# A change to a kernel

A Trainium2 kernel in raw Bass. Each change is traced through the code before it is run; then its result is given, and at the end why.

## The inputs

From the reference program:

~~~python
kernel_name = 'mk_gnn_resnorm_d2_gnn_r8_a479c0'
~~~

The reference program's inputs, by name, type and shape:

~~~text
x: float32 [1024, 768]
src: int32 [16384]
dst: int32 [16384]
L0_gnn_W1: float32 [768, 6144]
L0_gnn_a_src1: float32 [8, 768]
L0_gnn_a_dst1: float32 [8, 768]
L0_gnn_b1: float32 [6144]
L0_gnn_W2: float32 [6144, 768]
L0_gnn_a_src2: float32 [1, 768]
L0_gnn_a_dst2: float32 [1, 768]
L0_gnn_b2: float32 [768]
L1_gnn_W1: float32 [768, 768]
L1_gnn_b1: float32 [768]
L1_gnn_W2: float32 [768, 768]
L1_gnn_b2: float32 [768]
~~~

## The kernel

This version passes the check below. Parts that the changes do not touch are left out, as marked.

~~~python
import concourse.bass as bass
from concourse import mybir
from contextlib import ExitStack
F32 = mybir.dt.float32
F32R = mybir.dt.float32r
BF16 = mybir.dt.bfloat16
F16 = mybir.dt.float16
I16 = mybir.dt.int16
I32 = mybir.dt.int32
ALU = mybir.AluOpType
ACT = mybir.ActivationFunctionType
AX = mybir.AxisListType
P = 128
N = 1024
NB = N // P
D = 768
FB = D // P
HC = D // 2
H = 8
# ... lines 20 to 22 left out
HNB = HALF // P
# ... lines 24 to 31 left out
def split_products(nc, out, stationary, moving, first, last, grouped=True):
# ... lines 33 to 36 left out
def gnn_resnorm(nc, x, src, dst, gat_w1, gat_a_src1, gat_a_dst1, gat_b1, gat_w2, gat_a_src2, gat_a_dst2, gat_b2,
# ... lines 38 to 40 left out
    def sem(name):
        held.append(nc.alloc_semaphore(name=f"{name}_{stage[0]}"))
        return held[-1]
# ... lines 44 to 48 left out
    with ctx:
        place = [SBUF_FROM]
        def sb(name, shape, dt, at=place):
            size = 2 if dt in (BF16, F16, I16) else 4
            for n in shape[1:]:
                size *= n
            t = nc.alloc_sbuf_tensor_at(name, shape, dt, offset=at[0])
            at[0] += -(-size // 32) * 32
            assert at[0] <= SBUF_TO, (name, at[0])
            return t
        countT = sb("countT", [P, NB, N], I16)
        ident = sb("ident", [P, P], F32)
        ones = sb("ones", [P, P], F32)
# ... lines 62 to 67 left out
        many_i = sb("many_i", [1, 8], I32)
        dinv = sb("dinv", [P, NB], F32)
# ... lines 70 to 74 left out
        banks = [ctx.enter_context(nc.psum_tensor(f"bank{i}", [P, 512], F32)) for i in range(8)]
        logits_d = nc.dram_tensor("logits_scratch", [2 * H, N], F32, kind="Internal").ap()
        expo_d = nc.dram_tensor("expo_scratch", [2 * HNB, P], F32, kind="Internal").ap()
        dinv_d = nc.dram_tensor("dinv_scratch", [NB, P], F32, kind="Internal").ap()
        mask_d = nc.dram_tensor("mask_scratch", [P, NB * N], BF16, kind="Internal").ap()
        h2_d = nc.dram_tensor("h2_scratch", [N, D], F32, kind="Internal").ap()
        x1_d = nc.dram_tensor("x1_scratch", [N, D], F32, kind="Internal").ap()
# ... lines 82 to 85 left out
        at = [FREE]
# ... lines 87 to 98 left out
def graph_and_logits(nc, sb, sem, FREE, banks, t):
    x, countT, ident, ones, zero_r, xh, xl = t["x"], t["countT"], t["ident"], t["ones"], t["zero_r"], t["xh"], t["xl"]
    src_logit, src_logit02, dst_logit, bias1 = t["src_logit"], t["src_logit02"], t["dst_logit"], t["bias1"]
    dinv, gcn_bias1, many_i, a2_cols = t["dinv"], t["gcn_bias1"], t["many_i"], t["a2_cols"]
    logits_d, dinv_d, mask_d, gat_w1 = t["logits_d"], t["dinv_d"], t["mask_d"], t["gat_w1"]
    at = [FREE]
# ... lines 105 to 114 left out
    logitT = nc.alloc_sbuf_tensor_at("logitT", [2 * H, N], F32, offset=at[0])
    count = [sb(f"count{i}", [P, N], F32, at) for i in range(2)]
    mask = sb("mask", [P, 2, N], BF16, at)
    dinvT = nc.alloc_sbuf_tensor_at("dinvT", [NB, P], F32, offset=at[0])
# ... lines 119 to 138 left out
    many = sb("many", [P, NB + 1], F32, at)
# ... lines 140 to 152 left out
    logitT_full, logitT_done, logit_full, logit_done, logits_out = (sem(n) for n in ("logitT_full", "logitT_done", "logit_full", "logit_done", "logits_out"))
    deg_step, root_done, dinv_done, dinvT_full, dinvT_done, dinv_out = (sem(n) for n in ("deg_step", "root_done", "dinv_done", "dinvT_full", "dinvT_done", "dinv_out"))
    mask_out = [sem(f"mask_out{i}") for i in range(2)]
    many_step, many_full, many_done = sem("many_step"), sem("many_full"), sem("many_done")
# ... lines 157 to 160 left out
    with nc.Block() as block:
        @block.sync
        def _(sp):
# ... lines 164 to 168 left out
                sp.dma_start(small_in[:, i, :], t[name].rearrange("a (k p) -> (a k) p", p=P)).then_inc(small_rows_in, 16)
            sp.dma_start(small_in[:, 2, :], t["gcn_b1"].rearrange("(k p) -> k p", p=P)).then_inc(small_rows_in, 16)
            for h in range(NB + 1):
                if h < H:
                    if h >= 2:
                        sp.wait_ge(v_sum, (h - 1) * 2 * BY_VECTOR)
                        sp.wait_ge(product_sum, (h - 1) * 2 * (FB - BY_VECTOR))
                    for k, name in enumerate(("gat_a_src1", "gat_a_dst1")):
                        sp.dma_start(a_bc[:, h % 2, k, :], t[name][h, :].partition_broadcast(P)).then_inc(a_in[h % 2], 16)
                    sp.dma_start(w[h % 2][:, :, :], gat_w1[:, h * D:(h + 1) * D].rearrange("(f p) c -> p f c", p=P)).then_inc(w_in[h % 2], 16)
                if h >= 1:
                    b = h - 1
                    sp.wait_ge(mask_done, b + 1)
                    sp.dma_start(mask_d[:, b * N:(b + 1) * N], mask[:, b % 2, :]).then_inc(mask_out[b % 2], 16)
            sp.wait_ge(dinvT_done, 1)
            sp.dma_start(dinv_d, dinvT[:, :]).then_inc(dinv_out, 16)
            sp.wait_ge(logitT_done, 2)
            sp.dma_start(logits_d, logitT[:, :]).then_inc(logits_out, 16)
            for i in range(2):
                sp.wait_ge(mask_out[i], 16 * NB // 2)
            sp.wait_ge(dinv_out, 16)
            sp.wait_ge(logits_out, 16)
        @block.gpsimd
        def _(pool):
            nc.gpsimd.memset(ident[:, :], 0.0).then_inc(const_g, 1)
            nc.gpsimd.iota(node_i[:, :], pattern=[[1, N]], base=0, channel_multiplier=0).then_inc(const_g, 1)
            nc.gpsimd.iota(quad_i[:, :], pattern=[[1, ET // 4], [0, 4]], base=0, channel_multiplier=0).then_inc(const_g, 1)
            nc.gpsimd.iota(block_i[:, :], pattern=[[P, NB]], base=0, channel_multiplier=0).then_inc(const_g, 1)
            pool.wait_ge(const_g, 4)
            nc.gpsimd.affine_select(out=ident[:, :], in_=ident[:, :], compare_op=ALU.not_equal, fill=1.0, base=0,
                                    pattern=[[-1, P]], channel_multiplier=1).then_inc(const_g, 1)
            n = 0
# ... lines 201 to 210 left out
        def _(dve):
            nc.vector.memset(zero_b[:, :], 0.0).then_inc(const_v, 1)
            nc.vector.memset(ones[:, :], 1.0).then_inc(const_v, 1)
# ... lines 214 to 219 left out
            nc.vector.tensor_scalar(zero_r[:, :], ones[:, :], 0.0, None, ALU.mult).then_inc(const_v, 1)
# ... lines 221 to 276 left out
                        dve.wait_ge(hot_free[b], q * 4 + (j + 1))
                        nc.vector.tensor_scalar(hot_src[j][:, :], node_h[:, :], edgeT[:, 0, bass.ds(tile, 1)], None, ALU.is_equal)
                        nc.vector.tensor_scalar(hot_dst[j][:, :], node_h[:, b * P:(b + 1) * P], edgeT[:, 1, bass.ds(tile, 1)], None,
                                                ALU.is_equal).then_inc(hot_ready[b], 1)
                beside_block(b)
            nc.vector.tensor_tensor(deg[:, :], deg_parts[:, :, 0], deg_parts[:, :, 1], ALU.add).then_inc(deg_step, 1)
            dve.wait_ge(deg_step, 1)
            nc.vector.tensor_scalar(deg[:, :], deg[:, :], 1.0, None, ALU.add).then_inc(deg_step, 1)
            dve.wait_ge(deg_step, 2)
            nc.vector.tensor_scalar(many[:, 0:NB], deg[:, :], EXACT_COUNT, None, ALU.is_gt).then_inc(many_step, 1)
            dve.wait_ge(many_step, 1)
            nc.vector.tensor_reduce(many[:, NB:NB + 1], many[:, 0:NB], AX.X, ALU.add).then_inc(many_step, 1)
            dve.wait_ge(root_done, 1)
            nc.vector.reciprocal(dinv[:, :], deg[:, :]).then_inc(dinv_done, 1)
            dve.wait_ge(many_full, 1)
            nc.vector.tensor_copy(many_i[0:1, 0:1], banks[5][0:1, 0:1]).then_inc(many_done, 1)
            dve.wait_ge(logit_full, 1)
            nc.vector.tensor_copy(logit[:, :, :], banks[6][:, 0:NB * 2 * H].rearrange("p (b r) -> p b r", b=NB)).then_inc(logit_done, 1)
            dve.wait_ge(logit_done, 1)
            by_head = logit[:, :, :].rearrange("p b (h k) -> p k h b", k=2)
            nc.vector.tensor_copy(src_logit[:, :, :], by_head[:, 0, :, :]).then_inc(logit_done, 1)
            nc.vector.tensor_scalar(src_logit02[:, :, :], by_head[:, 0, :, :], SLOPE, None, ALU.mult).then_inc(logit_done, 1)
            nc.vector.tensor_copy(dst_logit[:, :, :], by_head[:, 1, :, :]).then_inc(logit_done, 1)
        @block.scalar
        def _(act):
            def group_out(g):
                kind, n, i = g
                bank = banks[5 + group[g] % 3]
                act.wait_ge(turned, group[g] + 1)
                if kind == "x":
                    to, frm = xT[:, n // 2, (n % 2) * 512:(n % 2 + 1) * 512], bank[:, :]
                else:
                    to, frm = countT[:, 4 * i:4 * i + 4, n * P:(n + 1) * P], bank[:, :].rearrange("p (s d) -> p s d", s=4)
                nc.scalar.copy(to, frm).then_inc(turned_out, 1)
            def sum_products(h, fs):
                for f in fs:
# ... lines 313 to 318 left out
            nc.scalar.copy(bias1[:, :], banks[4][:, 0:H * FB]).then_inc(cols_done, 1)
            nc.scalar.copy(a2_cols[:, :, :], banks[4][:, 256:256 + 2 * FB].rearrange("p (k c) -> p c k", k=2)).then_inc(cols_done, 1)
            nc.scalar.copy(gcn_bias1[:, :], banks[4][:, 256 + 2 * FB:256 + 3 * FB]).then_inc(cols_done, 1)
            act.wait_ge(x_in, 16)
            for b in range(NB):
                nc.scalar.copy(xh[:, b, :], xr[:, b, :]).then_inc(x_hi, 1)
                sum_products(b, range(BY_VECTOR, BY_VECTOR + 2))
                act.wait_ge(count_full, b + 1)
                if b >= 2:
                    act.wait_ge(turned, group[("count", b - 2, 1)] + 1)
                    act.wait_ge(mask_done, b - 1)
                for i in range(2):
                    nc.scalar.activation(count[b % 2][:, i * 512:(i + 1) * 512], banks[2 * (b % 2) + i][:, :], ACT.Copy,
                                         accum_out=deg_parts[:, b, i:i + 1]).then_inc(count_out, 1)
                for g in order[b]:
                    group_out(g)
                sum_products(b, range(BY_VECTOR + 2, FB))
            act.wait_ge(many_step, 2)
            nc.scalar.activation(deg[:, :], deg[:, :], ACT.Sqrt).then_inc(root_done, 1)
            act.wait_ge(dinvT_full, 1)
            nc.scalar.copy(dinvT[:, :], banks[7][0:NB, 0:P]).then_inc(dinvT_done, 1)
            for i in range(2):
                act.wait_ge(logitT_full, i + 1)
                nc.scalar.copy(logitT[:, i * 512:(i + 1) * 512], banks[i][0:2 * H, :]).then_inc(logitT_done, 1)
        @block.tensor
        def _(pe):
            pe.wait_ge(const_g, 5)
            pe.wait_ge(edge_cast, 1)
            for i in range(2):
                nc.tensor.transpose(banks[5 + i][:, 0:P], edge_f[:, i, :], ident[:, :]).then_inc(edgeT_full, 1)
            pe.wait_ge(span_done, 5)
            nc.tensor.transpose(banks[7][0:NB, 0:P], touch[:, 0, :], ident[:, :]).then_inc(span_full, 1)
            pe.wait_ge(small_rows_in, 64)
            K = H * FB
            nc.tensor.transpose(banks[4][:, 0:K], rows_in[:, :], ident[0:K, 0:K])
            for i in range(3):
                last = nc.tensor.transpose(banks[4][:, 256 + i * FB:256 + (i + 1) * FB], small_in[:, i, :], ident[0:FB, 0:FB])
            last.then_inc(cols_full, 1)
            def turn(g):
                kind, n, i = g
# ... lines 359 to 362 left out
                if kind == "x":
# ... lines 364 to 366 left out
                for j, part in enumerate(parts):
                    last = nc.tensor.transpose(bank[:, j * P:(j + 1) * P], part, ident[:, :])
# ... lines 369 to 371 left out
            for b in range(NB):
# ... lines 373 to 381 left out
                        pe.wait_ge(hot_ready[b], q * 4 + (j + 1))
                        for i in range(2):
                            last = nc.tensor.matmul(pair[i][:, :], hot_dst[j][:, :], hot_src[j][:, i * 512:(i + 1) * 512],
                                                    start=False, stop=False, skip_group_check=True)
                        last.then_inc(hot_free[b], 1)
                for i in range(2):
                    last = nc.tensor.matmul(pair[i][:, :], zero_b[:, 0:P], zero_b[:, :], start=False, stop=True, skip_group_check=True)
                last.then_inc(count_full, 1)
                for g in order[b]:
                    if g == ("count", b, 0):
# ... lines 392 to 400 stand in the diff
                for f in range(FB):
                    last = nc.tensor.matmul(banks[i][0:2 * H, :], v[:, f, :], xT[:, f, i * 512:(i + 1) * 512], start=(f == 0), stop=(f == FB - 1))
                last.then_inc(logitT_full, 1)
            for b in range(NB):
                if b % 4 == 0:
# ... lines 406 to 411 stand in the diff
RAW, PARTS = 3, 4
def attention_heads(nc, sb, sem, FREE, banks, t):
    countT, ident, ones, zero_r, xh, xl = t["countT"], t["ident"], t["ones"], t["zero_r"], t["xh"], t["xl"]
    src_logit, src_logit02, dst_logit, bias1 = t["src_logit"], t["src_logit02"], t["dst_logit"], t["bias1"]
    logits_d, expo_d, mask_d, h2_d = t["logits_d"], t["expo_d"], t["mask_d"], t["h2_d"]
    gat_w1, gat_w2 = t["gat_w1"], t["gat_w2"]
    at = [FREE]
    ph = sb("ph", [P, NB, HALF], F32R, at)
    pl = sb("pl", [P, NB, HALF], F32R, at)
    yh = sb("yh", [P, FB, HALF], F32R, at)
# ... lines 422 to 427 left out
    wr = sb("wr", [P, RAW, D], F32, at)
    expo_bc = sb("expo_bc", [P, 2, HALF], F32, at)
    psum_rows = sb("psum_rows", [P, HALF], F32, at)
    rden = sb("rden", [P, HALF], F32, at)
    pf = sb("pf", [P, 2, HALF], F32, at)
    e_at = at[0]
    e1 = sb("e1", [P, 2, HALF], F32, at)
    e2 = sb("e2", [P, 2, HALF], F32, at)
    r_at = at[0]
    he = sb("he", [P, 2, HALF], F32, at)
    hr = sb("hr", [P, 2, HALF], F32, at)
# ... lines 439 to 445 stand in the diff
    rows = nc.alloc_sbuf_tensor_at("rows", [P, 2, D], F32, offset=r_at)
    cols = nc.alloc_sbuf_tensor_at("cols", [P, FB, HALF], F32, offset=h_at)
    U = 2 * H
    w_in = [sem(f"w_in{i}") for i in range(RAW)]
    w_hi = sem("w_hi")
# ... lines 451 to 457 stand in the diff
    p_sum = sem("p_sum")
    den_full, den_out, rden_done = sem("den_full"), sem("den_out"), sem("rden_done")
    y_full, y_hi = sem("y_full"), sem("y_hi")
    y_out = sem("y_out")
    y_lo = sem("y_lo")
    h_out = sem("h_out")
    h_sum, h_hi = sem("h_sum"), sem("h_hi")
    h_lo = sem("h_lo")
    cols_done, rows_turned, rows_done, cols_saved = sem("cols_done"), sem("rows_turned"), sem("rows_done"), sem("cols_saved")
    rows_saved = [sem(f"rows_saved{i}") for i in range(2)]
    def units(engine, unit):
        with engine.Fori(0, H - 1) as h:
            unit(h, 0, h, (0, h + 1), False)
        unit(H - 1, 0, H - 1, (1, 0), False)
        unit(H, 1, 0, (1, 1), True)
        with engine.Fori(1, H - 1) as h:
# ... lines 474 to 480 stand in the diff
        def _(sp):
            def load_row(h):
                sp.dma_start(row_bc[:, :], logits_d[bass.ds(h * 2, 1), :].rearrange("a n -> (a n)").partition_broadcast(P)).then_inc(row_in, 16)
# ... lines 484 to 491 stand in the diff
                kind, k = STEPS[s]
                i = s % RAW
                sp.wait_ge(w_lo, u * NS + (s + 1))
                if kind == "B":
                    sp.dma_start(wr[:, i, :].rearrange("p (f c) -> p f c", f=FB),
                                 gat_w1[:, bass.ds(h * D + k * P, P)].rearrange("(f p) c -> p f c", p=P)).then_inc(w_in[i], 16)
                else:
                    sp.dma_start(wr[:, i, :], gat_w2[bass.ds(h * D + k * P, P), :]).then_inc(w_in[i], 16)
            def unit(u, half, h, following, leaving):
                if following:
                    sp.wait_ge(p_lo, u * NB + (NB + 2))
                    load_row(following[1])
                    if following[0] != half:
                        sp.wait_ge(top_sum, (u + 1) * HNB)
# ... lines 506 to 512 stand in the diff
                            sp.wait_ge(rows_done, 2 * b + 2)
                            sp.dma_start(h2_d[b * P:(b + 1) * P, :], rows[:, b % 2, :]).then_inc(rows_saved[b % 2], 16)
            load_row(0)
            load_mask(0)
            exponents_to_all(0)
            units(sp, unit)
            for i in range(2):
                sp.wait_ge(rows_saved[i], 16 * HNB // 2)
        @block.gpsimd
        def _(pool):
            def sum_rows(v):
                for i in range(1, NB):
                    pool.wait_ge(p_full, v * NB + (i + 3))
                    if i >= 2:
                        pool.wait_ge(p_sum, v * 7 + (i + 1))
                    before = pf[:, 0, :] if i == 1 else psum_rows[:, :]
                    nc.gpsimd.tensor_tensor(psum_rows[:, :], before, pf[:, i % 2, :], ALU.add).then_inc(p_sum, 1)
            def unit(u, half, h, following, leaving):
                if following:
                    pool.wait_ge(den_full, u + 1)
                    sum_rows(u + 1)
            pool.sem_inc(p_sum, 2)
            sum_rows(0)
# ... lines 536 to 544 stand in the diff
                nc.scalar.activation(e2[:, i % 2, :], expo_bc[:, 1, :], ACT.Exp, bias=src_logit02[:, bass.ds(h, 1), i]).then_inc(e_done, 1)
            def weight_high(v, i):
                act.wait_ge(p_full, v * NB + (i + 3))
                nc.scalar.copy(ph[:, i, :], pf[:, i % 2, :]).then_inc(p_hi, 1)
            def chunk_high(u, s):
                act.wait_ge(w_in[s % RAW], u * (NS // RAW * 16) + (s // RAW + 1) * 16)
                act.wait_ge(w_used, u * NS + (s + 1))
                nc.scalar.copy(wh[:, s % PARTS, :], wr[:, s % RAW, :]).then_inc(w_hi, 1)
            def unit(u, half, h, following, leaving):
                if leaving:
                    act.wait_ge(w_used, u * NS + PARTS)
                    for f in range(FB):
                        nc.scalar.copy(cols[:, f, :], banks[f][:, :]).then_inc(cols_done, 1)
                for f in range(FB):
                    if f < PARTS:
# ... lines 560 to 567 stand in the diff
                for s, (kind, k) in enumerate(STEPS):
                    if following and s < NB:
                        exponentials(u + 1, following[1], s)
                    if kind == "B":
                        act.wait_ge(w_used, u * NS + (s + 1 + PARTS))
                        if leaving and k == 0:
                            for i in range(2):
                                act.wait_ge(rows_saved[i], 16 * HNB // 2)
                        act.wait_ge(h_lo, u * FB + (k + 2))
                        b = bias1[:, bass.ds(h * FB + k, 1)]
                        nc.scalar.activation(he[:, k % 2, :], work_bank("B", k)[:, :], ACT.Exp, bias=b)
                        nc.scalar.activation(hr[:, k % 2, :], work_bank("B", k)[:, :], ACT.Relu, bias=b).then_inc(h_out, 1)
                    if following and 1 <= s < NB + 1:
                        weight_high(u + 1, s - 1)
# ... lines 582 to 588 stand in the diff
                    exponentials(0, 0, i)
                if i >= 1:
                    weight_high(0, i - 1)
            units(act, unit)
        @block.vector
        def _(dve):
            def exponents(v, half, h, ready=None):
                if ready:
                    ready()
                for c in range(HNB):
                    nc.vector.tensor_tensor_reduce(out=junk[:, c, :], in0=mask[:, c, :], in1=row_bc[:, :], scale=1.0, scalar=LOWEST,
# ... lines 600 to 602 left out
                nc.vector.tensor_tensor(top[:, :], top[:, :], ad, ALU.add).then_inc(expo_step, 1)
                dve.wait_ge(expo_step, v * 4 + 1)
                nc.vector.scalar_tensor_tensor(out=top[:, :], in0=top[:, :], scalar=SLOPE, in1=top[:, :], op0=ALU.mult, op1=ALU.max).then_inc(expo_step, 1)
                dve.wait_ge(expo_step, v * 4 + 2)
                nc.vector.tensor_tensor(expo[:, 0, :], ad, top[:, :], ALU.subtract).then_inc(expo_step, 1)
                nc.vector.scalar_tensor_tensor(out=expo[:, 1, :], in0=ad, scalar=SLOPE, in1=top[:, :], op0=ALU.mult, op1=ALU.subtract).then_inc(expo_step, 1)
# ... lines 609 to 614 left out
                nc.vector.scalar_tensor_tensor(out=pf[:, i % 2, :], in0=e1[:, i % 2, :], scalar=1.0,
                                               in1=countT[:, i, half * HALF:(half + 1) * HALF], op0=ALU.min, op1=ALU.mult).then_inc(p_full, 1)
            def weight_low(v, i):
                dve.wait_ge(p_hi, v * NB + (i + 1))
                nc.vector.tensor_tensor(pl[:, i, :], pf[:, i % 2, :], ph[:, i, :].bitcast(F32), ALU.subtract).then_inc(p_lo, 1)
            def chunk_low(u, s):
                dve.wait_ge(w_hi, u * NS + (s + 1))
                nc.vector.tensor_tensor(wl[:, s % PARTS, :], wr[:, s % RAW, :], wh[:, s % PARTS, :].bitcast(F32), ALU.subtract).then_inc(w_lo, 1)
            def unit(u, half, h, following, leaving):
                dve.wait_ge(den_full, u + 1)
                dve.wait_ge(y_out, u * FB + 1)
# ... lines 626 to 633 stand in the diff
                        chunk_low(u, 0)
# ... lines 635 to 644 stand in the diff
                            if b >= 2:
                                dve.wait_ge(rows_saved[b % 2], 16)
                            for i in range(2):
                                dve.wait_ge(rows_turned, 2 * b + i + 1)
                                nc.vector.tensor_copy(rows[:, b % 2, i * HC:(i + 1) * HC], banks[(2 * b + i) % FB][:, 0:HC]).then_inc(rows_done, 1)
                    if f < FB:
                        dve.wait_ge(y_full, u * FB + (f + 1))
                        dve.wait_ge(y_lo, u * FB + (f + 1))
                        nc.vector.tensor_tensor(yf[:, f % 2, :], work_bank("A", f)[:, :], rden[:, :], ALU.mult).then_inc(y_out, 1)
                    if 1 <= f < PARTS:
                        chunk_low(u, f)
# ... lines 656 to 658 left out
                for s, (kind, k) in enumerate(STEPS):
                    if following and s < NB:
                        weight_products(u + 1, following[0], s)
                    if kind == "B":
# ... lines 663 to 671 left out
                    if following and 1 <= s < NB + 1:
                        weight_low(u + 1, s - 1)
                    if s + PARTS < NS:
                        chunk_low(u, s + PARTS)
            dve.sem_inc(w_lo, RAW)
            dve.sem_inc(p_full, 2)
            dve.sem_inc(p_lo, 2)
            dve.sem_inc(y_lo, 2)
            dve.sem_inc(h_lo, 3)
            dve.sem_inc(y_out, 1)
            dve.wait_ge(row_in, 16)
            dve.wait_ge(mask_in, 16)
            exponents(0, 0, 0)
            for i in range(NB + 1):
                if i < NB:
                    weight_products(0, 0, i)
                if i >= 1:
                    weight_low(0, i - 1)
# ... lines 690 to 698 stand in the diff
            def close_banks():
                for f in range(FB):
                    last = nc.tensor.matmul(banks[f][:, :], zero_r[:, :], xl[:, 0, 0:HALF], start=False, stop=True, skip_group_check=True)
                return last
            def unit(u, half, h, following, leaving):
                pe.wait_ge(p_sum, u * 7 + 9)
                pe.wait_ge(h_out, u * FB + 2)
                nc.tensor.matmul(work_bank("sums")[:, :], ones[:, :], psum_rows[:, :], start=True, stop=True).then_inc(den_full, 1)
                pe.wait_ge(p_lo, u * NB + (NB + 2))
# ... lines 708 to 725 stand in the diff
                            for i in range(2):
                                n = 2 * b + i
                                if n >= FB:
                                    pe.wait_ge(rows_done, n - FB + 1)
                                for j in range(3):
                                    last = nc.tensor.transpose(banks[n % FB][:, j * P:(j + 1) * P], cols[:, 3 * i + j, b * P:(b + 1) * P], ident[:, :])
                                last.then_inc(rows_turned, 1)
                if leaving:
                    pe.wait_ge(rows_done, 2 * HNB)
                    open_banks()
                for s, (kind, k) in enumerate(STEPS):
                    i = s % PARTS
                    pe.wait_ge(w_lo, u * NS + (s + 1 + RAW))
                    if kind == "B":
                        if k == 0:
                            pe.wait_ge(y_out, u * FB + FB)
                        if k >= 2:
                            pe.wait_ge(h_out, u * FB + (k + 1))
                        for f in range(FB):
                            if k == 0:
                                pe.wait_ge(y_lo, u * FB + (f + 3))
                            fs = slice(f * P, (f + 1) * P)
                            last = split_products(nc, work_bank("B", k)[:, :], (wh[:, i, fs], wl[:, i, fs]), (yh[:, f, :], yl[:, f, :]),
                                                  f == 0, f == FB - 1)
                    else:
                        pe.wait_ge(h_lo, u * FB + (k + 4))
                        for f in range(FB):
                            fs = slice(f * P, (f + 1) * P)
                            last = split_products(nc, banks[f][:, :], (wh[:, i, fs], wl[:, i, fs]), (hh[:, k % 3, :], hl[:, k % 3, :]),
                                                  False, False, grouped=False)
                    if s == NS - 1 and following and following[0] != half:
                        last = close_banks()
                    last.then_inc(w_used, 1)
            open_banks()
            pe.sem_inc(w_used, PARTS)
            exponents_turned(0)
            units(pe, unit)
            close_banks()
NORM_STEPS, NORM_ROOT = 6, 4
def normalise(nc, dve, row, stats, moments, root, n, added, step, root_done):
    dve.wait_ge(added, 2 * n + 2)
    for i in range(2):
        nc.vector.bn_stats(stats[:, i, :], row[:, i * HC:(i + 1) * HC]).then_inc(step, 1)
    dve.wait_ge(step, NORM_STEPS * n + 2)
    nc.vector.bn_aggr(moments, stats.rearrange("p i s -> p (i s)")).then_inc(step, 1)
    dve.wait_ge(step, NORM_STEPS * n + 3)
    nc.vector.tensor_scalar(root, moments[:, 1:2], LN_EPS, None, ALU.add).then_inc(step, 1)
    dve.wait_ge(root_done, n + 1)
    nc.vector.reciprocal(root, root).then_inc(step, 1)
    dve.wait_ge(step, NORM_STEPS * n + 5)
    nc.vector.tensor_scalar(row, row, moments[:, 0:1], root, ALU.subtract, ALU.mult).then_inc(step, 1)
def counts_high(nc, high, countT, half, i):
    return nc.scalar.copy(high[:, i, :], countT[:, i, half * HALF:(half + 1) * HALF])
def loops_high(nc, high, countT, ident, half, c):
    i = half * HNB + c
    return nc.vector.tensor_tensor(high[:, i, c * P:(c + 1) * P], countT[:, i, i * P:(i + 1) * P], ident[:, :], ALU.add)
def counts_low(nc, dve, low, high, countT, ident, half, number, step, done):
    for i in range(NB):
# ... lines 784 to 787 left out
        if loops:
            tile = slice(c * P, (c + 1) * P)
            dve.wait_ge(step, number * HNB + c + 1)
            nc.vector.tensor_tensor(low[:, i, tile], low[:, i, tile].bitcast(F32), ident[:, :], ALU.add).then_inc(done, 1)
def second_attention(nc, sb, sem, banks, t):
    x, countT, ident, dinv, ones, a2_cols = t["x"], t["countT"], t["ident"], t["dinv"], t["ones"], t["a2_cols"]
# ... lines 794 to 797 left out
    at = [t["counts_at"]]
# ... lines 799 to 815 left out
    expo = sb("expo2", [P, 2, NB], F32, at)
# ... lines 817 to 820 left out
    at = [t["sx_at"]]
# ... lines 822 to 848 left out
    PIECES = [(logit2[:, 0, :], row_bc[:, :], half) for half in range(2)] + \
             [(expo[:, k, :], expo_bc[:, k, :], half) for half in range(2) for k in range(2)]
    with nc.Block() as block:
# ... lines 852 to 883 left out
        def _(act):
            def row_high(b):
                nc.scalar.copy(gh[:, b, 0:D], h2[:, b, :]).then_inc(g_hi, 1)
            def spread_to_sbuf(n):
                _, to, half = PIECES[n]
                act.wait_ge(spread, n + 1)
                nc.scalar.copy(to[:, half * HALF:(half + 1) * HALF], banks[6 + n % 2][:, :]).then_inc(spread_out, 1)
# ... lines 891 to 897 left out
            for f in range(0, FB, 2):
                nc.scalar.copy(cols[:, f, :], banks[f][:, :]).then_inc(cols_s, 1)
# ... lines 900 to 904 left out
            for b in range(HNB):
                for i in range(2):
                    act.wait_ge(turned, 2 * b + i + 1)
                    nc.scalar.copy(h2[:, HNB + b, i * HC:(i + 1) * HC], banks[(2 * b + i) % FB][:, 0:HC]).then_inc(turned_out, 1)
# ... lines 909 to 914 left out
            for half in range(2):
                for i in range(NB + 1):
# ... lines 917 to 927 left out
                    if i >= 1:
                        act.wait_ge(p_full, half * NB + i)
                        nc.scalar.copy(ph[half][:, i - 1, :], pf[:, (i - 1) % 2, :]).then_inc(p_hi, 1)
            for b in range(NB):
# ... lines 932 to 934 left out
                if b < NB - LAST:
# ... lines 936 to 938 left out
                    nc.scalar.activation(sx[:, :], x1[:, b, :], ACT.Copy, scale=dinv[:, b:b + 1])
                nc.scalar.activation(sxh[:, b, :], x1[:, b, :], ACT.Copy, scale=dinv[:, b:b + 1]).then_inc(sx_hi, 1)
        @block.vector
        def _(dve):
            def diagonals(n):
# ... lines 944 to 946 left out
                for c in range(HNB):
                    b = half * HNB + c
                    nc.vector.tensor_scalar(diag[:, n % 2, c, :], ident[:, :], frm[:, b:b + 1], None, ALU.mult).then_inc(diag_done, 1)
# ... lines 950 to 966 left out
            zeros = ident[:, 0:2 * NB].rearrange("p (b c) -> p b c", c=2)
# ... lines 968 to 997 left out
            nc.vector.tensor_tensor(expo[:, 0, :], logit2[:, 1, :], top[:, :], ALU.subtract).then_inc(small, 1)
            nc.vector.scalar_tensor_tensor(out=expo[:, 1, :], in0=logit2[:, 1, :], scalar=SLOPE, in1=top[:, :], op0=ALU.mult, op1=ALU.subtract).then_inc(small, 1)
# ... lines 1000 to 1022 left out
            for c in range(HNB):
                loops_high(nc, ch, countT, ident, 0, c).then_inc(c_loops, 1)
            for b in range(NB):
# ... lines 1026 to 1028 left out
                if b >= NB - LAST:
                    dve.wait_ge(sx_hi, b + 1)
                    nc.vector.scalar_tensor_tensor(out=sxl[:, b, :], in0=x1[:, b, :], scalar=dinv[:, b:b + 1], in1=sxh[:, b, :].bitcast(F32),
                                                   op0=ALU.mult, op1=ALU.subtract).then_inc(sx_lo_v, 1)
        @block.tensor
        def _(pe):
            def spread_piece(n):
# ... lines 1036 to 1038 left out
                nc.tensor.matmul(banks[6 + n % 2][:, :], ones[:, :], diag[:, n % 2, :, :].rearrange("p c n -> p (c n)"),
# ... lines 1040 to 1055 left out
            for b in range(HNB):
                for i in range(2):
# ... lines 1058 to 1060 left out
                    for j in range(3):
                        last = nc.tensor.transpose(banks[n % FB][:, j * P:(j + 1) * P], cols[:, 3 * i + j, b * P:(b + 1) * P], ident[:, :])
# ... lines 1063 to 1085 left out
def graph_convolution(nc, sb, sem, banks, t):
    countT, ident, dinv, gcn_bias1, many_i = t["countT"], t["ident"], t["dinv"], t["gcn_bias1"], t["many_i"]
    dinv_d, x1_d, gcn_w1, gcn_w2, out = t["dinv_d"], t["x1_d"], t["gcn_w1"], t["gcn_w2"], t["out"]
    x1, xh, xl, ch, cl = t["x1"], t["sxh"], t["sxl"], t["ch"], t["cl"]
    at = [t["x1_at"]]
# ... lines 1091 to 1093 left out
    at = [t["FREE_LATE"]]
# ... lines 1095 to 1099 left out
    wr = sb("gwr", [P, RAW, D], F32, at)
# ... lines 1101 to 1111 left out
    w_in = [sem(f"gw_in{i}") for i in range(RAW)]
    w_hi, w_lo, w_used = sem("gw_hi"), sem("gw_lo"), sem("gw_used")
    c_hi, c_loops, c_step, c_lo = sem("gc_hi"), sem("gc_loops"), sem("gc_step"), sem("gc_lo")
    y_full, y_out, y_hi, y_lo = (sem(n) for n in ("gy_full", "gy_out", "gy_hi", "gy_lo"))
# ... lines 1116 to 1126 left out
    with nc.Block() as block:
        @block.sync
        def _(sp):
            for half in range(2):
                for s in range(CH):
                    g, k = half * CH + s, s % FB
                    if g >= RAW:
                        sp.wait_ge(w_lo, g - RAW + 1)
                    if s < FB:
                        sp.dma_start(wr[:, g % RAW, :].rearrange("p (f c) -> p f c", f=FB),
                                     gcn_w1[:, k * P:(k + 1) * P].rearrange("(f p) c -> p f c", p=P)).then_inc(w_in[g % RAW], 16)
                    else:
                        sp.dma_start(wr[:, g % RAW, :], gcn_w2[k * P:(k + 1) * P, :]).then_inc(w_in[g % RAW], 16)
# ... lines 1140 to 1157 left out
        def _(act):
            def chunk_high(g):
                act.wait_ge(w_in[g % RAW], 16 * (g // RAW + 1))
                if g >= PARTS:
                    act.wait_ge(w_used, g - PARTS + 1)
                nc.scalar.copy(wh[:, g % PARTS, :], wr[:, g % RAW, :]).then_inc(w_hi, 1)
            for half in range(2):
                for f in range(FB):
                    if f < PARTS:
                        chunk_high(half * CH + f)
                    act.wait_ge(y_out, half * FB + f + 1)
                    nc.scalar.copy(yh[:, f, :], yf[:, f % 2, :]).then_inc(y_hi, 1)
# ... lines 1170 to 1183 left out
                if half == 1:
                    act.wait_ge(row_done[0], HNB)
                    act.wait_ge(row_done[1], HNB)
                    for b in range(HNB):
                        nc.scalar.copy(xh[:, b, :], rows[:, b, :]).then_inc(rows_hi, 1)
                for c in range(HNB):
                    row_full(act, half, c)
                    if half == 0:
                        nc.scalar.activation(rows[:, c, 0:HC], banks[2 * c][:, 0:HC], ACT.Copy, scale=dinv[:, c:c + 1]).then_inc(row_done[0], 1)
                    else:
                        for i in range(2):
                            nc.scalar.activation(xh[:, HNB + c, i * HC:(i + 1) * HC], banks[2 * c + i][:, 0:HC], ACT.Copy,
                                                 scale=dinv[:, HNB + c:HNB + c + 1]).then_inc(rows_hi, 1)
# ... lines 1197 to 1203 left out
        def _(dve):
            def chunk_low(g):
                dve.wait_ge(w_hi, g + 1)
                nc.vector.tensor_tensor(wl[:, g % PARTS, :], wr[:, g % RAW, :], wh[:, g % PARTS, :].bitcast(F32), ALU.subtract).then_inc(w_lo, 1)
            counts_low(nc, dve, cl, ch, countT, ident, 0, 0, c_step, c_lo)
            for half in range(2):
                hs = slice(half * HALF, (half + 1) * HALF)
                for f in range(FB + 1):
                    if f < PARTS:
                        chunk_low(half * CH + f)
                    if f == 0 and half == 0:
                        dve.wait_ge(dinv_in, 16)
                    if f < FB:
# ... lines 1217 to 1220 left out
                        nc.vector.tensor_tensor(yf[:, f % 2, :], banks[f % 2][:, :], dinv_bc[:, hs], ALU.mult).then_inc(y_out, 1)
# ... lines 1222 to 1224 left out
                for k in range(FB):
                    dve.wait_ge(h_out, half * FB + k + 1)
                    nc.vector.tensor_tensor(hl[:, k, :], hf[:, k % 2, :], hh[:, k, :].bitcast(F32), ALU.subtract).then_inc(h_lo, 1)
                    if k + PARTS < CH:
                        chunk_low(half * CH + k + PARTS)
                if half == 0:
                    dve.wait_ge(c_hi, NB)
                    for c in range(HNB):
                        loops_high(nc, ch, countT, ident, 1, c).then_inc(c_loops, 1)
                    dve.wait_ge(c_loops, HNB)
                    counts_low(nc, dve, cl, ch, countT, ident, 1, 1, c_step, c_lo)
                for s in range(FB + PARTS, CH):
                    chunk_low(half * CH + s)
# ... lines 1238 to 1241 left out
                for c in range(HNB):
                    if half == 0:
                        row_full(dve, half, c)
                        nc.vector.tensor_scalar(rows[:, c, HC:D], banks[2 * c + 1][:, 0:HC], dinv[:, c:c + 1], None, ALU.mult).then_inc(row_done[1], 1)
                    else:
                        for i in range(2):
                            cs = slice(i * HC, (i + 1) * HC)
                            dve.wait_ge(rows_hi, HNB + 2 * c + i + 1)
                            nc.vector.scalar_tensor_tensor(out=xl[:, HNB + c, cs], in0=banks[2 * c + i][:, 0:HC], scalar=dinv[:, HNB + c:HNB + c + 1],
                                                           in1=xh[:, HNB + c, cs].bitcast(F32), op0=ALU.mult, op1=ALU.subtract).then_inc(rows_lo, 1)
            dve.wait_ge(c_hi, 2 * NB)
            for c in range(HNB):
                loops_high(nc, ch2, countT, ident, 0, c).then_inc(c_loops, 1)
            dve.wait_ge(c_loops, 2 * HNB)
            counts_low(nc, dve, cl2, ch2, countT, ident, 0, 2, c_step, c_lo)
            for n in range(NB):
# ... lines 1258 to 1260 left out
                for i in range(2):
                    cs = slice(i * HC, (i + 1) * HC)
                    nc.vector.scalar_tensor_tensor(out=x1[:, b, cs], in0=banks[2 * (n % 4) + i][:, 0:HC], scalar=dinv[:, b:b + 1], in1=x1[:, b, cs],
# ... lines 1264 to 1266 left out
        def _(pe):
            many = pe.value_load(many_i[0:1, 0:1], min_val=0, max_val=N * NB)
            for half in range(2):
# ... lines 1270 to 1272 left out
                for f in range(FB):
                    bank = banks[f % 2]
                    if f >= 2:
                        pe.wait_ge(y_out, half * FB + f - 1)
                    elif half:
# ... lines 1278 to 1281 left out
                    with pe.If(many > 0):
# ... lines 1283 to 1288 left out
                for k in range(FB):
# ... lines 1290 to 1293 left out
                    elif half:
# ... lines 1295 to 1302 left out
                for k in range(FB):
# ... lines 1304 to 1306 left out
                    for c in (0, 2, 3, 1) if k == 0 else range(HNB):
                        if k == 0 and c == 1:
                            pe.wait_ge(h_out, half * FB + FB)
                        elif k == 0 and half:
# ... lines 1311 to 1320 left out
            for n in range(NB):
# ... lines 1322 to 1332 left out
                for i, bank in enumerate(pair):
# ... lines 1334 to 1338 left out
                    with pe.If(many > 0):
# ... lines 1340 to 1349 left out
def kernel(**inputs):
# ... lines 1351 to 1356 left out
    for name in _INS:
        a = _np.ascontiguousarray(inputs[name])
        arrays[f"in_{name}"] = a
        args.append(nc.dram_tensor(f"in_{name}", a.shape, _mybir.dt.from_np(a.dtype), kind="ExternalInput").ap())
    out = nc.dram_tensor("out_0", (N, D), _mybir.dt.float32, kind="ExternalOutput").ap()
# ... lines 1362 to 1364 left out
~~~

## The check

Each version is built for the chip and then run in the instruction-level simulator with its race detector on. The run must end, and the outputs must be finite and agree with the reference within bounds. A version can fail by a data race, a semaphore race, a deadlock, NaN or inf, wrong values, a read of memory that it has not written, or a refusal by the build. The simulator fills memory that was never written with NaN and refuses most reads of bytes that still belong to an earlier tile.

## Change 1, to the kernel above

~~~diff
--- before.py
+++ after.py
@@ -392,9 +392,6 @@
                         pe.wait_ge(count_out, 2 * b + 2)
                     turn(g)
             pe.wait_ge(turned_out, len(group))
-            pe.wait_ge(dinv_done, 1)
-            nc.tensor.transpose(banks[7][0:NB, 0:P], dinv[:, :], ident[:, :]).then_inc(dinvT_full, 1)
-            nc.tensor.matmul(banks[5][0:1, 0:1], many[:, NB:NB + 1], ones[:, 0:1], start=True, stop=True).then_inc(many_full, 1)
             pe.wait_ge(v_sum, 2 * H * BY_VECTOR)
             pe.wait_ge(product_sum, 2 * H * (FB - BY_VECTOR))
             for i in range(2):
@@ -406,6 +403,9 @@
                     pe.wait_ge(logitT_done, b // 4 + 1)
                 last = nc.tensor.transpose(banks[6][:, b * 2 * H:(b + 1) * 2 * H], logitT[:, b * P:(b + 1) * P], ident[0:2 * H, 0:2 * H])
             last.then_inc(logit_full, 1)
+            pe.wait_ge(dinv_done, 1)
+            nc.tensor.transpose(banks[7][0:NB, 0:P], dinv[:, :], ident[:, :]).then_inc(dinvT_full, 1)
+            nc.tensor.matmul(banks[5][0:1, 0:1], many[:, NB:NB + 1], ones[:, 0:1], start=True, stop=True).then_inc(many_full, 1)
 STEPS = [("B", 0), ("B", 1)] + [s for k in range(2, FB) for s in (("C", k - 2), ("B", k))] + [("C", FB - 2), ("C", FB - 1)]
 AT = {s: n for n, s in enumerate(STEPS)}
 NS = len(STEPS)
@@ -439,7 +439,6 @@
     mask = sb("mask_half", [P, HNB, N], BF16, at)
     top = sb("top", [P, HNB], F32, at)
     expo = sb("expo", [P, 2, HNB], F32, at)
-    expoT = sb("expoT", [2 * HNB, P], F32, at)
     row_bc = nc.alloc_sbuf_tensor_at("row_bc", [P, N], F32, offset=e_at)
     yf = nc.alloc_sbuf_tensor_at("yf", [P, 2, HALF], F32, offset=e_at + 4 * N)
     junk = nc.alloc_sbuf_tensor_at("junk", [P, HNB, N], BF16, offset=r_at)
@@ -451,7 +450,7 @@
     w_lo = sem("w_lo")
     w_used = sem("w_used")
     row_in, mask_in, top_sum, expo_step = sem("row_in"), sem("mask_in"), sem("top_sum"), sem("expo_step")
-    expoT_full, expoT_out, expo_saved, expo_in = sem("expoT_full"), sem("expoT_out"), sem("expo_saved"), sem("expo_in")
+    expo_saved, expo_in = sem("expo_saved"), sem("expo_in")
     e_done, e_max, p_hi = sem("e_done"), sem("e_max"), sem("p_hi")
     p_full = sem("p_full")
     p_lo = sem("p_lo")
@@ -474,7 +473,7 @@
             unit(h + H, 1, h, (1, h + 1), False)
         unit(U - 1, 1, H - 1, None, False)
     def work_bank(kind, k=0):
-        at = {"sums": 0, "A": 1 + k + (k >= 3), "exponents": 4, "B": 8 + k}[kind]
+        at = {"sums": 0, "A": 1 + k, "B": 1 + FB + k}[kind]
         return banks[6 + at % 2]
     with nc.Block() as block:
         @block.sync
@@ -484,8 +483,8 @@
             def load_mask(half):
                 sp.dma_start(mask[:, :, :].rearrange("p b n -> p (b n)"), mask_d[:, half * HNB * N:(half + 1) * HNB * N]).then_inc(mask_in, 16)
             def exponents_to_all(v):
-                sp.wait_ge(expoT_out, v + 1)
-                sp.dma_start(expo_d, expoT[:, :]).then_inc(expo_saved, 16)
+                sp.wait_ge(expo_step, v * 4 + 4)
+                sp.dma_start(expo_d.rearrange("k p -> p k"), expo[:, :, :].rearrange("p k c -> p (k c)")).then_inc(expo_saved, 16)
                 sp.wait_ge(expo_saved, v * 16 + 16)
                 sp.dma_start(expo_bc[:, :, :].rearrange("p k n -> p (k n)"), expo_d.rearrange("k p -> (k p)").partition_broadcast(P)).then_inc(expo_in, 16)
             def load_chunk(u, h, s):
@@ -506,7 +505,7 @@
                         load_mask(following[0])
                 for s in range(NS):
                     load_chunk(u, h, s)
-                    if s == 5 and following:
+                    if s == RAW and following:
                         exponents_to_all(u + 1)
                     if s == 5 and leaving:
                         for b in range(HNB):
@@ -536,9 +535,6 @@
             units(pool, unit)
         @block.scalar
         def _(act):
-            def exponents_out(v):
-                act.wait_ge(expoT_full, v + 1)
-                nc.scalar.copy(expoT[:, :], work_bank("exponents")[0:2 * HNB, 0:P]).then_inc(expoT_out, 1)
             def exponentials(v, h, i):
                 act.wait_ge(p_full, v * NB + (i + 1))
                 nc.scalar.activation(e1[:, i % 2, :], expo_bc[:, 0, :], ACT.Exp, bias=src_logit[:, bass.ds(h, 1), i])
@@ -560,8 +556,6 @@
                         chunk_high(u, f)
                     act.wait_ge(y_out, u * FB + (f + 2))
                     nc.scalar.copy(yh[:, f, :], yf[:, f % 2, :]).then_inc(y_hi, 1)
-                    if f == 2 and following:
-                        exponents_out(u + 1)
                 if following:
                     act.wait_ge(expo_in, u * 16 + 32)
                 act.wait_ge(y_lo, u * FB + (FB + 2))
@@ -582,7 +576,6 @@
                     if s + PARTS < NS:
                         chunk_high(u, s + PARTS)
             act.sem_inc(h_out, 2)
-            exponents_out(0)
             act.wait_ge(expo_in, 16)
             for i in range(NB + 1):
                 if i < NB:
@@ -626,8 +619,13 @@
                 nc.vector.tensor_scalar(rden[:, :], work_bank("sums")[:, :], DEN_EPS, None, ALU.add).then_inc(den_out, 1)
                 dve.wait_ge(den_out, u + 1)
                 nc.vector.reciprocal(rden[:, :], rden[:, :]).then_inc(rden_done, 1)
-                if following:
+                dve.wait_ge(rden_done, u + 1)
+                def prepare():
+                    if not following:
+                        chunk_low(u, 0)
+                        return
                     def ready():
+                        dve.wait_ge(expo_saved, u * 16 + 16)
                         dve.wait_ge(h_lo, u * FB + 3)
                         dve.wait_ge(expo_step, u * 4 + 4)
                         dve.wait_ge(row_in, u * 16 + 32)
@@ -635,10 +633,9 @@
                         if following[0] != half:
                             dve.wait_ge(mask_in, 32)
                     exponents(u + 1, *following, ready)
-                else:
-                    chunk_low(u, 0)
-                dve.wait_ge(rden_done, u + 1)
                 for f in range(FB + 1):
+                    if f == 1:
+                        prepare()
                     if f == 3 and leaving:
                         dve.wait_ge(top_sum, (u + 2) * HNB)
                         for b in range(HNB):
@@ -690,9 +687,6 @@
             units(dve, unit)
         @block.tensor
         def _(pe):
-            def exponents_turned(v):
-                pe.wait_ge(expo_step, v * 4 + 4)
-                nc.tensor.transpose(work_bank("exponents")[0:2 * HNB, 0:P], expo[:, :, :].rearrange("p k c -> p (k c)"), ident[:, :]).then_inc(expoT_full, 1)
             def open_banks():
                 for f in range(FB):
                     nc.tensor.matmul(banks[f][:, :], zero_r[:, :], xl[:, 0, 0:HALF], start=True, stop=False, skip_group_check=True)
@@ -708,18 +702,13 @@
                 for f in range(FB):
                     if f == 1:
                         pe.wait_ge(den_out, u + 1)
-                    elif f == 4 and following:
-                        pe.wait_ge(expoT_out, u + 2)
                     elif f >= 2:
-                        pe.wait_ge(y_out, u * FB + (f if f != 3 else f + 1))
+                        pe.wait_ge(y_out, u * FB + f)
                     fs = slice(f * P, (f + 1) * P)
                     for b in range(NB):
                         last = split_products(nc, work_bank("A", f)[:, :], (xh[:, b, fs], xl[:, b, fs]), (ph[:, b, :], pl[:, b, :]),
                                               b == 0, b == NB - 1)
                     last.then_inc(y_full, 1)
-                    if f == 2 and following:
-                        pe.wait_ge(y_out, u * FB + 3)
-                        exponents_turned(u + 1)
                     if f == 2 and leaving:
                         pe.wait_ge(cols_done, FB)
                         for b in range(HNB):
~~~

### Trace

1. The diff, hunk by hunk.
   - 392: removes from the tensor queue `pe.wait_ge(dinv_done, 1)`, the `dinv` transpose into bank 7 (`dinvT_full`) and the `many` matmul into bank 5 (`many_full`), which stood before the logit matmuls.
   - 406: puts the same three lines after the `logitT` transposes into bank 6 and `logit_full`.
   - 439, 451: `expoT`, `expoT_full` and `expoT_out` go.
   - 474: `work_bank` gets new numbers: A at 1+k, B at 7+k.
   - 484: `exponents_to_all` waits for `expo_step` and stores `expo` through a rearranged `expo_d`.
   - 506: `exponents_to_all(u + 1)` moves from s == 5 to s == 3.
   - 536, 560, 582: `exponents_out` and its calls go from the scalar queue.
   - 626, 635: the exponents of the next unit move into `prepare()` at f == 1, with a new wait on `expo_saved`.
   - 690, 708: `exponents_turned` and its waits go, and the `y_out` wait becomes `u * FB + f`.

2. Hunks 392 and 406, tensor side. The new order is:
   - `turned_out`, `v_sum` and `product_sum` waits;
   - for i = 0, 1: six matmuls into `banks[i][0:2 * H, :]`, then `logitT_full` +1;
   - for b = 0..7: at b = 0 `pe.wait_ge(logitT_done, 1)`, at b = 4 `pe.wait_ge(logitT_done, 2)`, then a transpose of `logitT`;
   - `logit_full` +1, the wait on `dinv_done`, then `dinvT_full` +1 and `many_full` +1.
   
   So `dinvT_full` is now raised only after `logitT_done` has reached 2.

3. Who raises `logitT_done`? The scalar queue, in its tail, which no hunk touches: `act.wait_ge(many_step, 2)`, the Sqrt with `root_done`, `act.wait_ge(dinvT_full, 1)`, `nc.scalar.copy(dinvT...)` with `dinvT_done`, and only then the loop `act.wait_ge(logitT_full, i + 1)` with `nc.scalar.copy(logitT...)`, which increments `logitT_done`. The Trainium skill (Architecture — The Big Picture) says each engine has its own instruction stream and that streams meet only through semaphores. A wait therefore stops the later instructions of its own stream.

4. Hand run.
   - Vector: `deg_step` reaches 2, `many_step` 2, then it waits for `root_done`.
   - Scalar: `many_step` is 2, the Sqrt runs, `root_done` is 1, and it stops at `dinvT_full` >= 1 with the value 0.
   - Vector: the reciprocal gives `dinv_done` 1, then it stops at `many_full` >= 1 with the value 0.
   - Tensor: the `v_sum` and `product_sum` totals come from work that precedes these tails in scalar and vector order (`sum_products(b, range(BY_VECTOR + 2, FB))` closes scalar's last block). The matmuls run and `logitT_full` becomes 2. At b = 0 tensor stops at `logitT_done` >= 1 with the value 0.
   
   Scalar needs `dinvT_full` from tensor, and tensor needs `logitT_done` from scalar. This is a cycle of two.

5. Could anything else break it? `dinvT_full` comes from `.then_inc(dinvT_full, 1)` on the moved transpose, which is its one printed increment. `logitT_done` has its printed increment only in the scalar loop, and it appears elsewhere only in waits. No `sem_inc` on either is printed in this block. The vector queue is parked on `many_full`, whose matmul is also behind tensor's wait. Sync does no better: `sp.wait_ge(dinvT_done, 1)` precedes its own wait on `logitT_done`. Before the change the `dinvT_full` transpose preceded the wait on `logitT_done`, so scalar could pass. The cycle holds on any schedule.

6. Places after it, `work_bank`. "sums" is bank 6; A uses 7, 6, 7, 6, 7, 6; B uses 7, 6, 7, 6, 7, 6. Is A f = 1 over "sums" safe? `pe.wait_ge(den_out, u + 1)` covers the vector read. A f = 2 in bank 7 waits for `y_out` u·6+2; with the preset 1 that is the read of f = 0. A f = 5 waits for u·6+5, the read of f = 3. B k = 0 waits for u·6+6, that is five reads, f = 0..4; bank 7 was last read by f = 4, so it is covered. B k = 1 in bank 6 needs the read of f = 5. Its tensor predecessors include `pe.wait_ge(y_lo, u * FB + (f + 3))` at f = 5, u·6+8, which with the preset 2 means all six low parts, and those follow the read of f = 5. The next "sums" waits for `h_out` u·6+2, all six Relu reads of the unit before. The banks close.

7. Store of `expo`. The source is [128, 8] fp32, and the destination is `expo_d` walked as p k with a last-dim step of 128 elements. The Trainium skill (DMA: Bandwidth & Descriptors) says a strided last dim lowers to one descriptor per element: 1,024 over 16 engines is 64 each, far under 65,535. SBUF partitions come from dim 0. The layout k·128 + p equals what the transposed store wrote. The printed lines do not show whether the builder objects to a non-contiguous pattern. Slow, but legal by the skill.

8. Does overwriting `expo` race with that store? `ready()` waits for `expo_saved` u·16+16, the store of version u, before version u+1. The store waits for `expo_step` v·4+4, the four increments of version v. `expo_bc` of version u is read by `exponentials(u, ...)`, whose results went into `weight_products` on vector before version u+1's exponents. That is closed.

9. Does the move to s == 3 or to f == 1 make a cycle? The load of chunk 3 needs `w_lo` u·NS+4, with the preset 3 the low part of chunk 0, and vector issues the low parts of chunks 1 to 3 in its f loop. Vector's `prepare` needs `row_in`, which sync raises at the start of the unit after `p_lo`. `y_out` of f = 0 precedes `prepare`, so tensor's f = 2 is free of it. No second cycle appears in the printed lines; part of `exponents` is left out.

10. Weighing. The attention hunks close on the printed lines, with the strided store as the lesser doubt. The reordered `dinv` transpose leaves scalar at `act.wait_ge(dinvT_full, 1)` and tensor at `pe.wait_ge(logitT_done, 1)`, in the first block, before any attention code and on every schedule. The forecast is a deadlock in `graph_and_logits`.

Verdict before the run: it deadlocks (chance of passing: 2 in 100).

### Result

The version was refused by the build.

~~~text
ValueError: Your last dimension for expo_scratch ap.ap=[[1, 128], [128, 8]] isn't contiguous! This results in O(n) DMAs for 1 element each. Fix or silence with `dma_start(..., allow_slow_non_contiguous=True)` or `with nc.allow_non_contiguous_dma(reason=...)`, which add [1, 1] padding
  line 84, in gnn_resnorm: attention_heads(nc, sb, sem, FREE_BESIDE_X, banks, locals())
  line 479, in attention_heads: @block.sync
  line 516, in _: exponents_to_all(0)
  line 487, in exponents_to_all: sp.dma_start(expo_d.rearrange("k p -> p k"), expo[:, :, :].rearrange("p k c -> p (k c)")).then_inc(expo_saved, 16)
~~~

## Trying a fix

The message refuses `expo_d.rearrange("k p -> p k")`: `expo_scratch` is walked as [[1, 128], [128, 8]], so its last dimension has 8 elements 128 apart, each a one-element transfer. The change set this off in `exponents_to_all` when the transposed `expoT` went. Without the allowance that the message offers, the store must be contiguous without that transpose, and the load must not become strided instead. So `expo_scratch` and `expo_bc` take `expo`'s own order, and the permutation moves to the scalar engine's two reads, which are no DMA. Two faults stand behind this one. The tensor queue still calls `exponents_turned(0)`, whose definition the change removed; the call must go. Step 4's cycle, `dinvT_full` against `logitT_done`, opens when scalar's `dinvT` copy follows its `logitT` copies, which keeps the new tensor order.

~~~diff
--- before.py
+++ after.py
@@ -75,5 +75,5 @@
         banks = [ctx.enter_context(nc.psum_tensor(f"bank{i}", [P, 512], F32)) for i in range(8)]
         logits_d = nc.dram_tensor("logits_scratch", [2 * H, N], F32, kind="Internal").ap()
-        expo_d = nc.dram_tensor("expo_scratch", [2 * HNB, P], F32, kind="Internal").ap()
+        expo_d = nc.dram_tensor("expo_scratch", [P, 2 * HNB], F32, kind="Internal").ap()
         dinv_d = nc.dram_tensor("dinv_scratch", [NB, P], F32, kind="Internal").ap()
         mask_d = nc.dram_tensor("mask_scratch", [P, NB * N], BF16, kind="Internal").ap()
@@ -336,9 +336,9 @@
             act.wait_ge(many_step, 2)
             nc.scalar.activation(deg[:, :], deg[:, :], ACT.Sqrt).then_inc(root_done, 1)
-            act.wait_ge(dinvT_full, 1)
-            nc.scalar.copy(dinvT[:, :], banks[7][0:NB, 0:P]).then_inc(dinvT_done, 1)
             for i in range(2):
                 act.wait_ge(logitT_full, i + 1)
                 nc.scalar.copy(logitT[:, i * 512:(i + 1) * 512], banks[i][0:2 * H, :]).then_inc(logitT_done, 1)
+            act.wait_ge(dinvT_full, 1)
+            nc.scalar.copy(dinvT[:, :], banks[7][0:NB, 0:P]).then_inc(dinvT_done, 1)
         @block.tensor
         def _(pe):
@@ -427,5 +427,5 @@
     wl = sb("wl", [P, PARTS, D], F32R, at)
     wr = sb("wr", [P, RAW, D], F32, at)
-    expo_bc = sb("expo_bc", [P, 2, HALF], F32, at)
+    expo_bc = sb("expo_bc", [P, P, 2 * HNB], F32, at)
     psum_rows = sb("psum_rows", [P, HALF], F32, at)
     rden = sb("rden", [P, HALF], F32, at)
@@ -485,7 +485,7 @@
             def exponents_to_all(v):
                 sp.wait_ge(expo_step, v * 4 + 4)
-                sp.dma_start(expo_d.rearrange("k p -> p k"), expo[:, :, :].rearrange("p k c -> p (k c)")).then_inc(expo_saved, 16)
+                sp.dma_start(expo_d, expo[:, :, :].rearrange("p k c -> p (k c)")).then_inc(expo_saved, 16)
                 sp.wait_ge(expo_saved, v * 16 + 16)
-                sp.dma_start(expo_bc[:, :, :].rearrange("p k n -> p (k n)"), expo_d.rearrange("k p -> (k p)").partition_broadcast(P)).then_inc(expo_in, 16)
+                sp.dma_start(expo_bc[:, :, :].rearrange("p q k -> p (q k)"), expo_d.rearrange("q k -> (q k)").partition_broadcast(P)).then_inc(expo_in, 16)
             def load_chunk(u, h, s):
                 kind, k = STEPS[s]
@@ -538,6 +538,8 @@
             def exponentials(v, h, i):
                 act.wait_ge(p_full, v * NB + (i + 1))
-                nc.scalar.activation(e1[:, i % 2, :], expo_bc[:, 0, :], ACT.Exp, bias=src_logit[:, bass.ds(h, 1), i])
-                nc.scalar.activation(e2[:, i % 2, :], expo_bc[:, 1, :], ACT.Exp, bias=src_logit02[:, bass.ds(h, 1), i]).then_inc(e_done, 1)
+                nc.scalar.activation(e1[:, i % 2, :].rearrange("p (c q) -> p c q", c=HNB), expo_bc[:, :, 0:HNB].rearrange("p q c -> p c q"),
+                                     ACT.Exp, bias=src_logit[:, bass.ds(h, 1), i])
+                nc.scalar.activation(e2[:, i % 2, :].rearrange("p (c q) -> p c q", c=HNB), expo_bc[:, :, HNB:2 * HNB].rearrange("p q c -> p c q"),
+                                     ACT.Exp, bias=src_logit02[:, bass.ds(h, 1), i]).then_inc(e_done, 1)
             def weight_high(v, i):
                 act.wait_ge(p_full, v * NB + (i + 3))
@@ -748,5 +750,4 @@
             open_banks()
             pe.sem_inc(w_used, PARTS)
-            exponents_turned(0)
             units(pe, unit)
             close_banks()
~~~

Both sides of the store now end in 8 adjacent elements, and the load stays one flat run of 1,024. Element q * 8 + k * 4 + c reaches column c * 128 + q of `e1` or `e2`, as before. `expo_bc` keeps its 4,096 bytes per partition. Scalar raises `logitT_done` before waiting for `dinvT_full`, so the cycle opens, and no printed use of the removed names remains. The risks are a left-out reader of `expo_bc` and a hidden wait beside `prepare`; both look small. Chance of passing: 82 in 100.

The patched version passed the check.

The run confirms that the build accepts the new layout and that the permuted reads of `expo_bc` give right values; the patched version was not run on a chip. The patch cures the fault: the store is now contiguous and the check stays on. It keeps the change's removal of `expoT` and its new tensor order. The moved `dinvT` copy and the dropped call were not tested alone: that they are needed is argued from the printed lines, not shown by a run.

## Why change 1 failed

The deciding rule is the builder's: in raw Bass, a DMA whose last dimension is not contiguous is refused unless the caller allows it. The Trainium skill (DMA: Bandwidth & Descriptors) gives the cost behind it. Before the change a tensor-engine transpose and a scalar copy made `expoT`, [8, 128], so the store to `expo_d` went row by row. The refusal comes while the sync stream is being built, before any wait is simulated.

On a chip. The build refuses this version, so no program exists and nothing reaches a chip.

The trace in hindsight. Step 7 reached the right line, but settled only the descriptor count, the SBUF partitions and the layout. It left the builder's objection open, and step 10 called it "the lesser doubt". A build check comes before any run, so it outranks even a certain deadlock, and the forecast of step 10 was wrong.

Step 1 said that `exponents_turned` goes. Its definition and one call go, but `exponents_turned(0)` after `pe.sem_inc(w_used, PARTS)` is in no hunk of change 1. A call to an undefined name would stop the build as well, so step 10 was also wrong that the attention hunks close on the printed lines. The patched version removes the call.

The cycle of steps 3 to 5 follows from the printed order, but no run shown reached it. The patched version does not have it: the `logitT` copies now precede the `dinvT_full` wait on scalar.

To carry over. When a change gives a DMA a rearranged pattern, write out each side's pattern and check that the last dim steps by 1 before tracing any semaphore. Where the last dim is strided, the build in raw Bass refuses the DMA unless the call or its context allows it; one way to keep it contiguous, as here, is to let a compute engine's access pattern do the permutation. When a helper's definition is deleted, look for every call that the diff leaves in place.
